# A change to a kernel

A Trainium2 kernel in raw Bass for eight cores. Each change is traced through the code before it is run; then its result is given, and at the end why.

## The inputs

From the reference program:

~~~python
kernel_name = 'mk_adaln_d1_jaxref_r8_c58ec4'
~~~

The reference program's inputs, by name, type and shape, before any split over the cores:

~~~text
L0_attn_x: float32 [8, 512, 128]
L0_attn_wq: float32 [1024, 128]
L0_attn_wk: float32 [1024, 128]
L0_attn_wv: float32 [1024, 128]
L0_attn_wo: float32 [128, 1024]
L0_ffn_g_shared: float32 [128]
L0_ffn_W1_s: float32 [2, 128, 512]
L0_ffn_b1_s: float32 [2, 512]
L0_ffn_W2_s: float32 [2, 512, 128]
L0_ffn_b2_s: float32 [2, 128]
L0_ffn_g_routed: float32 [128]
L0_ffn_W1_r: float32 [8, 128, 512]
L0_ffn_b1_r: float32 [8, 512]
L0_ffn_W2_r: float32 [8, 512, 128]
L0_ffn_b2_r: float32 [8, 128]
L0_ffn_centroids: float32 [128, 8]
L0_c: float32 [8, 128]
L0_wmod: float32 [128, 768]
~~~

## The kernel

This version passes the check below. Parts that the changes do not touch are left out, as marked.

~~~python
from contextlib import ExitStack
import concourse.bass as bass
from concourse import mybir
F32 = mybir.dt.float32
F32R = mybir.dt.float32r
ACT = mybir.ActivationFunctionType
ALU = mybir.AluOpType
AX = mybir.AxisListType
CORES = 8
P = 128
SEQ, C = 512, 128
CHUNKS, DH = 16, 64
PAIRS = CHUNKS // 2
GT = SEQ // CHUNKS
NPOS = GT * CHUNKS
GROUPS = SEQ // GT
QUADS, GQ = SEQ // P, P // GT
IT = NPOS // P
KQ = GQ * IT
TILES = QUADS * KQ
E_S, E_R, HID = 2, 8, 512
E = E_S + E_R
HT = HID // P
TOPK = 2
EPS_LN = 1e-5
EPS_RMS = float(2.0 ** -23)
EULER = 2.718281828459045
RING_S, RING_T, RING_P = 3, 2, 6
RING_H, RING_G, RING_Y, RING_W = 2, 4, 3, 2
EARLY = 6
T_LAG = 5
QK_AT, V_AT, Y_AT = (0, 4, 8, 12), (3, 7, 11, 15), (12, 13, 14, 15)
PV_AT = (12, 13, 13, 14, 16, 16, 17, 17)
O_AT = 18
TAIL, LAST_TAIL = 32, 77
LAST = 97
HALF_SEQ = SEQ // 2
E_HALVED = E_S + 1
UNITS = ([(e, h, t, HALF_SEQ) for t in (0, HALF_SEQ) for e in range(E_HALVED) for h in range(HT)]
         + [(e, h, 0, SEQ) for e in range(E_HALVED, E) for h in range(HT)])
NU, NA = len(UNITS), E_HALVED * HT
MOD_AT, MOD_STEP, SPLIT_AT, WARM = 3, 2, 14, 20
A_AT = (67, 74, 75) + tuple(range(77, 97))
ROUTE_STEP = 13
W2_LAG, SEL, Y_LAG, END = 4, -3, 5, 9
GATES_AT = NA + 9
SUMS = 1 + E_R
LOW = 32
def end_of(s):
    return NA + (E_S + s) * HT - 1
def sum_of(e):
    return max(0, e - E_S + 1)
def chain(eng, sem):
    seen = [0]
    def link(ins):
        seen[0] += 1
        ins.then_inc(sem, 1)
        eng.wait_ge(sem, seen[0])
    return link
def program(nc, dram):
    with ExitStack() as ctx:
        sem = lambda name: ctx.enter_context(nc.semaphore(name))
        sb = lambda name, shape, dt=F32: ctx.enter_context(nc.sbuf_tensor("t_" + name, shape, dt))
        psum = lambda name: ctx.enter_context(nc.psum_tensor(name, [P, 512], F32))
        ident, lower = sb("ident", [P, P]), sb("lower", [P, E_R, E_R])
        x, hT = sb("x", [P, QUADS, C]), sb("hT", [P, QUADS, P])
        mod = sb("mod", [P, 4, C])
        modT = sb("modT", [P, 3])
        unH, unL = sb("unH", [P, SEQ], F32R), sb("unL", [P, SEQ], F32R)
        wq, wk, wv, wo = (sb(name, [P, CHUNKS * DH]) for name in ("wq", "wk", "wv", "wo"))
# ... lines 71 to 76 left out
        wmod = raw[:].rearrange("p r k n -> p (r k n)")[:, 0:6 * C]
        stats, mv, rstd = sb("stats", [P, 6]), sb("mv", [P, QUADS, 2]), sb("rstd", [P, QUADS])
        sign, signT = sb("sign", [P, 2, C]), sb("signT", [P, 1])
        Q, KH, KL = (sb(name, [P, 2, GQ, NPOS], F32R) for name in ("Q", "KH", "KL"))
        V = sb("V", [P, 2, GQ, IT, DH])
        prob = sb("prob", [P, RING_P, NPOS])
        PT = sb("PT", [P, GQ, IT, NPOS])
        O = sb("O", [P, PAIRS, P])
# ... lines 85 to 87 left out
        euler, minus_half = sb("euler", [P, E_R]), sb("minus_half", [P, 1])
# ... lines 89 to 92 left out
        GH, GL = KH[:, 0], KL[:, 0]
        part, acc = PT[:, 1, 0:3, :], PT[:, 1, 3, :]
        w_late = {"w1H": Q[:, 0], "w1L": Q[:, 1], "w2H": KH[:, 1], "w2L": KL[:, 1]}
        def weights(name, e):
            return w_early[name][:, e, :] if e < EARLY else w_late[name][:, e - EARLY, :]
        bank_s = [psum("bank_s%d" % i) for i in range(RING_S)]
        bank_t = [psum("bank_t%d" % i) for i in range(RING_T)]
        bank_o, bank_qkv, bank_yu = psum("bank_o"), psum("bank_qkv"), psum("bank_yu")
        VW = IT * DH
        ps_y, ps_u = bank_yu[:, 0:C], bank_yu[:, C:2 * C]
        first_qk = (bank_qkv, bank_s[0], bank_s[1], bank_s[2])
        first_v = (bank_yu, bank_t[1], bank_t[0], bank_o)
        ps_mod, ps_modT, ps_z = bank_yu, bank_t[1][:, VW:VW + 3], (bank_o, bank_t[0], bank_t[0], bank_t[0])
        bank_h, bank_y = (bank_s[0], bank_s[1]), (bank_t[0], bank_t[1], bank_o)
        bank_g, bank_x, bank_back = (bank_qkv, bank_s[2]), bank_yu, (bank_yu, bank_s[0])
        c_loaded, small_loaded = sem("c_loaded"), sem("small_loaded")
        wmod_loaded = [sem("wmod_loaded%d" % i) for i in range(2)]
        x_loaded = [sem("x_loaded%d" % q) for q in range(QUADS)]
        wk_loaded = [sem("wk_loaded%d" % i) for i in range(2)]
        wq_loaded, wv_loaded, wo_loaded = sem("wq_loaded"), sem("wv_loaded"), sem("wo_loaded")
        expert_loaded = [sem("expert_loaded%d" % i) for i in range(RING_W)]
        const_ready, exp_c, silu_ready, modT_done, modT_ready, mod_done, mod_out, wq_ready, wo_ready = map(sem, (
            "const_ready", "exp_c", "silu_ready", "modT_done", "modT_ready", "mod_done", "mod_out", "wq_ready",
            "wo_ready"))
        mv_ready, rstd_ready, z_ready, zT_done, h_ready = map(sem, (
            "mv_ready", "rstd_ready", "z_ready", "zT_done", "h_ready"))
        qk_done, part_hi, part_lo, k_copied, v_done, v_ready = map(sem, (
            "qk_done", "part_hi", "part_lo", "k_copied", "v_done", "v_ready"))
        s_done, max_done, exp_done, rden_done, p_scaled, t_done, t_out, pv_done, o_dve, o_act, y_done = map(sem, (
            "s_done", "max_done", "exp_done", "rden_done", "p_scaled", "t_done", "t_out", "pv_done", "o_dve", "o_act",
            "y_done"))
        x_new, mv2_ready, rstd2_ready, u_ready, ms_ready, rr_ready, un_ready, x_out = map(sem, (
            "x_new", "mv2_ready", "rstd2_ready", "u_ready", "ms_ready", "rr_ready", "un_ready", "x_out"))
        unT_done, un_hi, un_lo, logit_done, logit_out, score_exp, cent_ready = map(sem, (
# ... lines 127 to 133 left out
        HALF = (slice(0, DH), slice(DH, P))
        def wait(eng, s, count):
            if count > 0:
                eng.wait_ge(s, count)
        def by_group(rows, bank):
            return bank[rows, :].rearrange("p (c g t) -> p c g t", c=4, g=GQ)
        def into_groups(buf, rows, par, half, odd):
            v = buf[rows, par, :, :].rearrange("p g (c o t) -> p o c g t", o=2, t=GT)
            return v[:, odd, 4 * half:4 * half + 4]
        def o_half(m, p, odd):
            slot = (2 * p + m) % GQ
            return (O[HALF[odd], :, slot * GT:(slot + 1) * GT],
                    bank_o[HALF[m], :].rearrange("p (c o t) -> p o c t", o=2, t=GT)[:, odd])
        def qk_bank(quad, f):
            return first_qk[f] if quad == 0 else bank_qkv
        def v_bank(quad, slot):
            return (first_v[slot] if quad == 0 else bank_qkv)[:, 0:VW]
        def tail_quad(k, offset):
            if k == LAST_TAIL + offset:
                return QUADS - 1
            q, r = divmod(k - TAIL - offset, KQ)
            return q if r == 0 and 0 <= q < QUADS - 1 else None
        def units_at(k):
            return [A_AT.index(k)] if k in A_AT else []
        def g_buffer(u):
            return prob[:, (TILES + u % RING_G) % RING_P, 0:UNITS[u][3]]
        LATE_UNITS = range(len(A_AT), NU + END)
        def pe_qk(pe, quad, f):
            w, half = (wk, wq)[f // 2], f % 2
            if quad == 0:
                pe.wait_ge(*((wk_loaded[f], 16) if f < 2 else (wq_ready, 1)))
            else:
                pe.wait_ge(v_ready, GQ * quad + f)
            pe.wait_ge(h_ready, quad + 1)
            for c in range(4):
                pair = 4 * half + c
                mm = pe.matmul(qk_bank(quad, f)[:, c * P:(c + 1) * P], w[:, pair * P:(pair + 1) * P], hT[:, quad, :],
                               start=True, stop=True)
            mm.then_inc(qk_done, 1)
        def pe_v(pe, quad, slot):
            if quad == 0 and slot == 0:
                pe.wait_ge(wv_loaded, 16)
            if quad == 0 and slot == 2:
                pe.wait_ge(h_ready, QUADS)
            if quad:
                pe.wait_ge(part_lo, 2 * (4 * quad + slot) + 2)
            rows = wv[:].rearrange("p (a c d) -> p c a d", c=4, d=DH)
            for c in range(4):
                mm = pe.matmul(v_bank(quad, slot)[c * GT:(c + 1) * GT, :], hT[:, quad, slot * GT:(slot + 1) * GT],
                               rows[:, c], start=True, stop=True, tile_position=(0, c * GT))
            mm.then_inc(v_done, 1)
        def pe_slot(pe, k):
            if k < TILES:
                quad, kq = divmod(k, KQ)
                par, slot, i = quad % 2, kq // IT, k % IT
                if kq == 0:
                    pe.wait_ge(part_lo, 8 * (quad + 1))
                    pe.wait_ge(k_copied, 64 * (quad + 1))
                wait(pe, exp_done, k - RING_S + 1)
                for part in (KH, KL):
                    mm = pe.matmul(bank_s[k % RING_S][:], Q[:, par, slot, i * P:(i + 1) * P], part[:, par, slot, :],
                                   start=(part is KH), stop=(part is KL))
                mm.then_inc(s_done, 1)
                if quad + 1 < QUADS and kq in V_AT:
                    pe_v(pe, quad + 1, V_AT.index(kq))
            kt = k - T_LAG
            if 0 <= kt < TILES:
                pe.wait_ge(p_scaled, kt + 1)
                wait(pe, t_out, kt - RING_T + 1)
                for a in range(IT):
                    mm = pe.transpose(bank_t[kt % RING_T][:, a * P:(a + 1) * P],
                                      prob[:, kt % RING_P, a * P:(a + 1) * P], ident[:])
                mm.then_inc(t_done, 1)
            for j, at in enumerate(PV_AT):
                p, r = divmod(k - at, 8)
                if r == 0 and 0 <= p < GROUPS // 2:
                    pe_pv(pe, p, j)
            quad, kq = divmod(k, KQ)
            if quad + 1 < QUADS and kq in QK_AT:
                pe_qk(pe, quad + 1, QK_AT.index(kq))
            quad, kq = k // KQ - 1, k % KQ
            if kq in Y_AT and 0 <= quad < QUADS:
                if kq == Y_AT[0]:
                    pe.wait_ge(o_dve, 4 * (quad + 1))
                    pe.wait_ge(o_act, 4 * (quad + 1))
                    wait(pe, logit_out, quad)
                    pe.wait_ge(wo_ready, 2)
                done = 2 * Y_AT.index(kq)
                for c in range(done, done + 2) if quad < QUADS - 1 else range(PAIRS) if done == 0 else ():
                    mm = pe.matmul(ps_y, O[:, c, :], wo[:, c * C:(c + 1) * C], start=(c == 0), stop=(c == PAIRS - 1),
                                   skip_group_check=True)
                if kq == Y_AT[-1 if quad < QUADS - 1 else 0]:
                    mm.then_inc(y_done, 1)
            quad = tail_quad(k, 6)
            if quad is not None:
                pe.wait_ge(un_ready, quad + 1)
                wait(pe, logit_out, quad)
                pe.transpose(ps_u, unq[:], ident[:]).then_inc(unT_done, 1)
            quad = tail_quad(k, 9)
            if quad is not None:
                if quad == 0:
                    pe.wait_ge(cent_ready, 1)
                pe.wait_ge(un_lo, quad + 1)
                cols = slice(quad * P, (quad + 1) * P)
                for n, (un, ce) in enumerate(((unH, centH), (unL, centH), (unH, centL))):
                    mm = pe.matmul(ps_u[:, 0:E_R], un[:, cols], ce[:], start=(n == 0), stop=(n == 2),
                                   skip_group_check=True)
                mm.then_inc(logit_done, 1)
            for u in units_at(k):
                pe_unit(pe, u)
# ... lines 244 to 258 left out
        def pe_unit(pe, u):
# ... lines 260 to 278 left out
            for s in range(1, SUMS):
                if u == end_of(s) - SEL:
# ... lines 281 to 283 left out
                    wait(pe, gate_out, s - 2)
                    pe.matmul(bank_g[s % 2][:], sel[:, s - 1, :], gT[:], start=True, stop=True).then_inc(gate_done, 1)
            v = u - W2_LAG
            if 0 <= v < NU:
# ... lines 288 to 301 left out
                for n_pass, (w, g) in enumerate((("w2H", GH), ("w2H", GL), ("w2L", GH))):
                    mm = pe.matmul(bank_y[s % RING_Y][:, t0:t0 + n], weights(w, e)[:, h * P:(h + 1) * P],
                                   g[:, v % RING_G, 0:n], start=bool(first and n_pass == 0),
                                   stop=bool(closes and n_pass == 2), skip_group_check=True)
                mm.then_inc(w2_done, 1)
        def back_at(q):
            return bank_back[q // 2][:, q % 2 * P:(q % 2 + 1) * P]
        def pe_back(pe):
# ... lines 310 to 317 left out
            for q in range(QUADS):
                mm = pe.matmul(back_at(q), last[:, q * P:(q + 1) * P], ident[:], start=False, stop=True,
                               is_transpose=True, skip_group_check=True)
                if q % 2:
                    mm.then_inc(back_done, 1)
        def act_qk(act, quad, f):
            for odd in range(2):
                act.wait_ge(qk_done, 4 * quad + f + 1)
                act.activation(into_groups((KH, Q)[f // 2], HALF[0], quad % 2, f % 2, odd),
                               by_group(HALF[odd], qk_bank(quad, f)), ACT.Copy).then_inc(part_hi, 1)
        def act_slot(act, k):
            if k < TILES:
                act.wait_ge(max_done, k + 1)
                wait(act, t_done, k - RING_P + 1)
                r = k % RING_P
                act.activation(prob[:, r, :], bank_s[k % RING_S][:], ACT.Exp, bias=nmax[:, r:r + 1],
                               accum_out=den[:, r:r + 1]).then_inc(exp_done, 1)
                quad, kq = divmod(k, KQ)
                if quad + 1 < QUADS and kq in QK_AT:
                    act_qk(act, quad + 1, QK_AT.index(kq))
            kt = k - T_LAG
            if 0 <= kt < TILES:
                g, i = divmod(kt, IT)
                act.wait_ge(t_done, kt + 1)
                if i == 0:
                    wait(act, pv_done, g // 2 - 1)
                act.activation(PT[:, g % GQ, :, i * P:(i + 1) * P],
                               bank_t[kt % RING_T][:].rearrange("p (a q) -> p a q", a=IT), ACT.Copy).then_inc(t_out, 1)
            p, r = divmod(k - O_AT, 8)
            if r == 0 and 0 <= p < GROUPS // 2:
                act.wait_ge(pv_done, p + 1)
                wait(act, y_done, p // 2)
                for odd in range(2):
                    o, sums = o_half(1, p, odd)
                    act.activation(o, sums, ACT.Copy).then_inc(o_act, 1)
            quad = tail_quad(k, 3)
            if quad is not None:
                act.wait_ge(u_ready, quad + 1)
                act.activation(sq[:], uq[:], ACT.Square, accum_out=ms[:]).then_inc(ms_ready, 1)
            quad = tail_quad(k, 7)
            if quad is not None:
                act.wait_ge(unT_done, quad + 1)
                act.activation(unH[:, quad * P:(quad + 1) * P], ps_u, ACT.Copy).then_inc(un_hi, 1)
            if k == TILES + 1:
                act.preload_act_table_set("gelu_and_others")
            for u in units_at(k):
                act_unit(act, u)
        def act_unit(act, u):
# ... lines 366 to 375 left out
            if 0 <= v < NU:
# ... lines 377 to 380 left out
                act.wait_ge(g_ready, v + 1)
                act.activation(GH[:, v % RING_G, 0:n], g_buffer(v), ACT.Copy).then_inc(g_hi, 1)
            if u == GATES_AT + 1:
                act.wait_ge(gT_done, 1)
                act.wait_ge(gT_zero, 1)
                act.activation(gT[0:E_R, :], bank_x[0:E_R, :], ACT.Copy).then_inc(gT_hi, 1)
        def dve_qk(dve, quad, f, odd):
            dve.wait_ge(part_hi, 2 * (4 * quad + f) + odd + 1)
            hi, lo = ((KH, KL), (Q, Q))[f // 2]
            dve.tensor_tensor(into_groups(lo, HALF[f // 2], quad % 2, f % 2, odd), by_group(HALF[odd], qk_bank(quad, f)),
                              into_groups(hi, HALF[0], quad % 2, f % 2, odd), ALU.subtract).then_inc(part_lo, 1)
        def dve_v(dve, quad, slot):
            dve.wait_ge(v_done, GQ * quad + slot + 1)
            wait(dve, pv_done, 2 * (quad - 2) + slot // 2 + 1)
            dve.tensor_copy(V[:, quad % 2, slot, :, :], v_bank(quad, slot).rearrange("p (a d) -> p a d", d=DH)
                            ).then_inc(v_ready, 1)
        def dve_slot(dve, link, k):
            if k < TILES:
                r = k % RING_P
                dve.wait_ge(s_done, k + 1)
                dve.tensor_reduce(nmax[:, r:r + 1], bank_s[k % RING_S][:], AX.X, ALU.max, negate=True
                                  ).then_inc(max_done, 1)
            if 1 <= k <= TILES:
                r = (k - 1) % RING_P
                dve.wait_ge(exp_done, k)
                dve.reciprocal(rden[:, r:r + 1], den[:, r:r + 1]).then_inc(rden_done, 1)
            quad, kq = divmod(k - 1, KQ)
            if 1 <= quad + 1 < QUADS and kq in QK_AT:
                for odd in range(2):
                    dve_qk(dve, quad + 1, QK_AT.index(kq), odd)
            quad, kq = divmod(k, KQ)
            if quad + 1 < QUADS and kq in V_AT:
                dve_v(dve, quad + 1, V_AT.index(kq))
            p, r = divmod(k - O_AT, 8)
            if r == 0 and 0 <= p < GROUPS // 2:
                dve.wait_ge(pv_done, p + 1)
                wait(dve, y_done, p // 2)
                for odd in range(2):
                    o, sums = o_half(0, p, odd)
                    dve.tensor_copy(o, sums).then_inc(o_dve, 1)
            dve_tail(dve, link, k)
            for u in units_at(k):
                dve_unit(dve, u)
        def dve_mod(dve, link, step):
            g, gc = mod[:, 0:4:3, :], modT[:, 2:3]
            if step == 0:
                dve.wait_ge(mod_out, 2)
                dve.tensor_scalar(sign[:], g, 0.0, 2.0, ALU.is_ge, ALU.mult)
                link(dve.tensor_scalar(signT[:], gc, 0.0, 2.0, ALU.is_ge, ALU.mult))
# ... lines 430 to 440 left out
            if step in (6, 7):
                if step == 6:
                    dve.wait_ge(wo_loaded, 16)
                w = wo[:].rearrange("p (a c) -> p a c", c=C)[:, (step - 6) * PAIRS // 2:(step - 5) * PAIRS // 2]
                dve.tensor_tensor(w, w, mod[:, 0, :].unsqueeze(1).to_broadcast([P, PAIRS // 2, C]), ALU.mult
                                  ).then_inc(wo_ready, 1)
        def dve_tail(dve, link, k):
            quad = tail_quad(k, 0)
            if quad is not None:
                dve.wait_ge(y_done, quad + 1)
                wait(dve, x_out, quad)
                dve.tensor_tensor(xq[:], ps_y, x[:, quad, :], ALU.add).then_inc(x_new, 1)
                dve.wait_ge(x_new, quad + 1)
                link(dve.bn_stats(stats[:], xq[:]))
# ... lines 455 to 545 left out
        def split_link(ins):
            pool_links[0](ins)
        def pool_slot(pool, k):
# ... lines 549 to 555 left out
            if quad is not None:
                pool.wait_ge(mv2_ready, quad + 1)
                pool_links[0](pool.tensor_scalar(rstd2[:], mv2[:, 1:2], EPS_LN, 1.0, ALU.add, ALU.mult))
                pool.tensor_tensor(rstd2[:], rstd2[:], minus_half[:], ALU.pow).then_inc(rstd2_ready, 1)
            quad = tail_quad(k, 4)
            if quad is not None:
                pool.wait_ge(ms_ready, quad + 1)
                pool_links[0](pool.tensor_scalar(rr[:], ms[:], C * EPS_RMS, 1.0, ALU.add, ALU.mult))
                pool.tensor_tensor(rr[:], rr[:], minus_half[:], ALU.pow).then_inc(rr_ready, 1)
                pool_links[0](pool.tensor_tensor(gu[:], uq[:], mod[:, 3, :], ALU.mult))
                pool.tensor_tensor(x[:, quad, :], xq[:], gu[:], ALU.add).then_inc(x_out, 1)
            quad = tail_quad(k, 11)
            if quad is not None:
                pool.wait_ge(logit_out, quad + 1)
                pool.tensor_tensor(score[:, quad, :], euler[:], neg_logit[:, quad, :], ALU.pow).then_inc(score_exp, 1)
            if k in SPLIT_SLOTS:
                split_step(pool, SPLIT_SLOTS.index(k))
        SPLIT_SLOTS = list(range(LAST))[SPLIT_AT::2][:5 * EARLY]
        def load_expert(eng, e):
            w1, w2, i = ("w1s", "w2s", e) if e < E_S else ("w1r", "w2r", e - E_S)
            done = expert_loaded[e % RING_W]
            eng.dma_start(raw[:, e % RING_W, 0, :], dram[w1][i]).then_inc(done, 16)
            eng.dma_start(raw[:, e % RING_W, 1, :].rearrange("p (h c) -> p h c", h=HT),
                          dram[w2][i].rearrange("(h p) c -> p h c", p=P)).then_inc(done, 16)
        def copy_keys(sp, quad):
            for half in range(2):
                for buf, ready in ((KH, part_hi), (KL, part_lo)):
                    sp.wait_ge(ready, 2 * (4 * quad + half) + 2)
                    cols = slice(8 * half * GT, 8 * (half + 1) * GT)
                    sp.dma_start(buf[HALF[1], quad % 2, :, cols].bitcast(F32),
                                 buf[HALF[0], quad % 2, :, cols].bitcast(F32)).then_inc(k_copied, 16)
        block = ctx.enter_context(nc.Block())
        @block.sync
        def _(sp):
            xr = dram["x"].rearrange("(q p) c -> p q c", p=P)
            sp.dma_start(x[:, 0, :], xr[:, 0, :]).then_inc(x_loaded[0], 16)
            sp.dma_start(wmod[:, 0:2 * C], dram["wmod"][:, 0:2 * C]).then_inc(wmod_loaded[0], 16)
            for i in range(2):
                cols = slice(i * 4 * P, (i + 1) * 4 * P)
                sp.dma_start(wk[:, cols], dram["wkT"][:, cols]).then_inc(wk_loaded[i], 16)
            sp.dma_start(wq[:], dram["wqT"]).then_inc(wq_loaded, 16)
            sp.dma_start(wv[:], dram["wvT"]).then_inc(wv_loaded, 16)
            sp.dma_start(wmod[:, 2 * C:], dram["wmod"][:, 2 * C:]).then_inc(wmod_loaded[1], 16)
            for name, t in (("cent", cent), ("g2", g2), ("b1", b1), ("b2T", b2T)):
                sp.dma_start(t[:], dram[name]).then_inc(small_loaded, 16)
            sp.dma_start(wo[:], dram["woT"]).then_inc(wo_loaded, 16)
            copy_keys(sp, 0)
            sp.wait_ge(mod_done, 2)
            for e in range(RING_W):
                load_expert(sp, e)
            nxt = RING_W
            for quad in range(1, QUADS):
                copy_keys(sp, quad)
                if quad == QUADS - 2:
                    sp.wait_ge(w_split, 2 * (nxt - RING_W + 1))
                    load_expert(sp, nxt)
                    nxt += 1
            for e in range(nxt, E):
                sp.wait_ge(w_split, 2 * (e - RING_W + 1))
                load_expert(sp, e)
            out = dram["out"].rearrange("(q p) c -> p q c", p=P)
            for i in range(2):
                half = slice(i * QUADS // 2, (i + 1) * QUADS // 2)
                sp.wait_ge(res_ready, i + 1)
                sp.dma_start(out[:, half, :], x[:, half, :]).then_inc(stored, 16)
            sp.wait_ge(stored, 32)
        @block.tensor
        def _(pe):
            pe.wait_ge(const_ready, 1)
            for i in range(WARM):
                pe.transpose(bank_s[0][:, 0:P], ident[:], ident[:])
            pe.wait_ge(wmod_loaded[0], 16)
            pe.wait_ge(z_ready, 1)
            pe.transpose(ps_z[0][:, 0:P], hT[:, 0, :], ident[:]).then_inc(zT_done, 1)
            pe.wait_ge(silu_ready, 1)
            for k in range(2):
                mm = pe.matmul(ps_modT[:, k:k + 1], wmod[:, k * C:(k + 1) * C], sc[:], start=True, stop=True)
            mm.then_inc(modT_done, 1)
            for f in range(4):
                pe_qk(pe, 0, f)
                if f == 1:
                    for q in range(1, QUADS):
                        pe.wait_ge(z_ready, q + 1)
                        mm = pe.transpose(ps_z[q][:, q * P:(q + 1) * P], hT[:, q, :], ident[:])
                    mm.then_inc(zT_done, 1)
            for slot in range(GQ):
                pe_v(pe, 0, slot)
            for k in range(LAST):
                pe_slot(pe, k)
                if k == MOD_AT:
                    pe.wait_ge(wmod_loaded[1], 16)
                    pe.wait_ge(silu_ready, 2)
                    pe.wait_ge(v_ready, 1)
                    pe.matmul(ps_mod[:], scB[:], wmod[:, 2 * C:6 * C], start=True, stop=True).then_inc(mod_done, 1)
                if k == MOD_AT + MOD_STEP:
                    pe.wait_ge(mod_out, 1)
                    pe.matmul(ps_mod[:, 0:1], wmod[:, 5 * C:6 * C], sc[:], start=True, stop=True).then_inc(mod_done, 1)
            for u in LATE_UNITS:
                pe_unit(pe, u)
            pe_back(pe)
        @block.scalar
        def _(act):
            act.preload_act_table_set("exp_and_others")
            act.dma_start(cT[:], dram["cT"]).then_inc(c_loaded, 16)
            xr = dram["x"].rearrange("(q p) c -> p q c", p=P)
            for q in range(1, QUADS):
                act.dma_start(x[:, q, :], xr[:, q, :]).then_inc(x_loaded[q], 16)
            act.wait_ge(c_loaded, 16)
            act.activation(ec[:], cT[:], ACT.Exp, scale=-1.0).then_inc(exp_c, 1)
            act.wait_ge(modT_ready, 1)
            for q in range(QUADS):
                act.wait_ge(zT_done, min(q, 1) + 1)
                act.activation(hT[:, q, :], ps_z[q][:, q * P:(q + 1) * P], ACT.Identity, scale=modT[:, 1:2],
                               bias=modT[:, 0:1]).then_inc(h_ready, 1)
                if q == 0:
                    for f in range(2):
                        act_qk(act, 0, f)
            for f in range(2, 4):
                act_qk(act, 0, f)
            for k in range(LAST):
                act_slot(act, k)
                if k == MOD_AT:
                    act.wait_ge(mod_done, 1)
                    act.activation(mod[:].rearrange("p k c -> p (k c)"), ps_mod[:], ACT.Copy).then_inc(mod_out, 1)
                if k == MOD_AT + MOD_STEP:
                    act.wait_ge(mod_done, 2)
                    act.activation(modT[:, 2:3], ps_mod[:, 0:1], ACT.Copy).then_inc(mod_out, 1)
            for u in LATE_UNITS:
                act_unit(act, u)
        @block.vector
        def _(dve):
            link = chain(dve, dve_chain)
            def statistics(q):
                dve.wait_ge(x_loaded[q], 16)
                wait(dve, mv_ready, q)
                link(dve.bn_stats(stats[:], x[:, q, :]))
                dve.bn_aggr(mv[:, q, :], stats[:]).then_inc(mv_ready, 1)
            def normalized(q):
                dve.wait_ge(mv_ready, q + 1)
                dve.wait_ge(rstd_ready, q + 1)
                dve.tensor_scalar(hT[:, q, :], x[:, q, :], mv[:, q, 0:1], rstd[:, q:q + 1], ALU.subtract, ALU.mult
                                  ).then_inc(z_ready, 1)
            statistics(0)
            dve.wait_ge(exp_c, 1)
            link(dve.tensor_scalar(ec[:], ec[:], 1.0, None, ALU.add))
            link(dve.reciprocal(ec[:], ec[:]))
            dve.tensor_tensor(sc[:], ec[:], cT[:], ALU.mult).then_inc(silu_ready, 1)
            normalized(0)
            dve.wait_ge(modT_done, 1)
            dve.tensor_copy(modT[:, 0:1], ps_modT[:, 0:1])
            dve.tensor_scalar(modT[:, 1:2], ps_modT[:, 1:2], 1.0, None, ALU.add).then_inc(modT_ready, 1)
            for q in range(1, QUADS):
                statistics(q)
            dve.wait_ge(silu_ready, 1)
            dve.tensor_copy(scB[:], sc[:].to_broadcast([P, P])).then_inc(silu_ready, 1)
            for q in range(1, QUADS):
                normalized(q)
            for f in range(4):
                for odd in range(2):
                    dve_qk(dve, 0, f, odd)
            for slot in range(GQ):
                dve_v(dve, 0, slot)
            for k in range(LAST):
                dve_slot(dve, link, k)
                if 0 <= k - MOD_AT - MOD_STEP - 1 < 8:
                    dve_mod(dve, link, k - MOD_AT - MOD_STEP - 1)
                if k == MOD_AT + 12:
                    dve.wait_ge(small_loaded, 64)
                    link(dve.tensor_copy(centH[:], cent[:]))
                    dve.tensor_tensor(centL[:], cent[:], centH[:], ALU.subtract).then_inc(cent_ready, 1)
                    dve.tensor_tensor(b2s[:], b2T[:, 0:1], b2T[:, 1:2], ALU.add)
                    dve.wait_ge(const_ready, 1)
                    dve.tensor_scalar(gT[:].rearrange("p (q c) -> p q c", q=QUADS),
                                      ident[:].unsqueeze(1).to_broadcast([P, QUADS, P]), 0.0, None, ALU.mult
                                      ).then_inc(gT_zero, 1)
                    dve.tensor_tensor(sel[:], ident[:, 0:E_R].unsqueeze(2).to_broadcast([P, E_R, P]),
                                      ident[:, LOW:LOW + E_R].unsqueeze(2).to_broadcast([P, E_R, P]), ALU.add
                                      ).then_inc(sel_ready, 1)
            for u in LATE_UNITS:
                dve_unit(dve, u)
            for i in range(2):
                half = slice(i * QUADS // 2, (i + 1) * QUADS // 2)
                dve.wait_ge(back_done, i + 1)
                dve.tensor_tensor(x[:, half, :], bank_back[i][:, 0:HALF_SEQ].rearrange(
                    "p (q c) -> p q c", c=C), x[:, half, :], ALU.add).then_inc(res_ready, 1)
        @block.gpsimd
        def _(pool):
            link = chain(pool, pool_chain)
            pool_links.append(link)
            link(pool.memset(ident[:], 0.0))
            pool.affine_select(out=ident[:], in_=ident[:], compare_op=ALU.not_equal, fill=1.0, base=0,
                               pattern=[[-1, P]], channel_multiplier=1).then_inc(const_ready, 1)
            link(pool.memset(minus_half[:], -0.5))
            for q in range(QUADS):
                pool.wait_ge(mv_ready, q + 1)
                link(pool.tensor_scalar(rstd[:, q:q + 1], mv[:, q, 1:2], EPS_LN, 1.0, ALU.add, ALU.mult))
                pool.tensor_tensor(rstd[:, q:q + 1], rstd[:, q:q + 1], minus_half[:], ALU.pow).then_inc(rstd_ready, 1)
            pool.wait_ge(wq_loaded, 16)
            pool.tensor_scalar(wq[:], wq[:], float(DH) ** -0.5, 1.0, ALU.mult, ALU.mult).then_inc(wq_ready, 1)
            link(pool.memset(lower[:], 1.0))
            pool.affine_select(out=lower[:], in_=lower[:], compare_op=ALU.is_gt, fill=0.0, base=0,
                               pattern=[[1, E_R], [-1, E_R]], channel_multiplier=0)
            pool.memset(euler[:], EULER)
            for k in range(LAST):
                pool_slot(pool, k)
            for i in range(5 * EARLY, 5 * E):
                split_step(pool, i)
            for s in range(1, SUMS - 1):
                pool.wait_ge(y_gated, s + 1)
                wait(pool, acc_done, s - 1)
                first = part[:, 0, :] if s == 1 else acc
                pool.tensor_tensor(acc, first, part[:, s % 3, :], ALU.add).then_inc(acc_done, 1)
def kernel(L0_attn_x, L0_attn_wq, L0_attn_wk, L0_attn_wv, L0_attn_wo, L0_ffn_g_shared, L0_ffn_W1_s, L0_ffn_b1_s,
           L0_ffn_W2_s, L0_ffn_b2_s, L0_ffn_g_routed, L0_ffn_W1_r, L0_ffn_b1_r, L0_ffn_W2_r, L0_ffn_b2_r,
# ... lines 770 to 788 left out
    dram = {k[:-5]: nc.dram_tensor(k, v.shape, F32, kind="ExternalInput").ap() for k, v in maps[0].items()}
    dram["out"] = nc.dram_tensor("out_dram", (SEQ, C), F32, kind="ExternalOutput").ap()
# ... lines 791 to 794 left out
~~~

## The check

Each version is built for the chip and then run in the instruction-level simulator with its race detector on. The run must end, and the outputs must be finite and agree with the reference within bounds. A version can fail by a data race, a semaphore race, a deadlock, NaN or inf, wrong values, a read of memory that it has not written, or a refusal by the build. The simulator fills memory that was never written with NaN and refuses most reads of bytes that still belong to an earlier tile.

## Change 1, to the kernel above

~~~diff
--- before.py
+++ after.py
@@ -23,6 +23,7 @@
 HT = HID // P
 TOPK = 2
 EPS_LN = 1e-5
+SCALE = float(DH) ** -0.5
 EPS_RMS = float(2.0 ** -23)
 EULER = 2.718281828459045
 RING_S, RING_T, RING_P = 3, 2, 6
@@ -30,6 +31,7 @@
 EARLY = 6
 T_LAG = 5
 QK_AT, V_AT, Y_AT = (0, 4, 8, 12), (3, 7, 11, 15), (12, 13, 14, 15)
+FIRST_V_AT = 1
 PV_AT = (12, 13, 13, 14, 16, 16, 17, 17)
 O_AT = 18
 TAIL, LAST_TAIL = 32, 77
@@ -100,24 +102,25 @@
         bank_o, bank_qkv, bank_yu = psum("bank_o"), psum("bank_qkv"), psum("bank_yu")
         VW = IT * DH
         ps_y, ps_u = bank_yu[:, 0:C], bank_yu[:, C:2 * C]
-        first_qk = (bank_qkv, bank_s[0], bank_s[1], bank_s[2])
-        first_v = (bank_yu, bank_t[1], bank_t[0], bank_o)
-        ps_mod, ps_modT, ps_z = bank_yu, bank_t[1][:, VW:VW + 3], (bank_o, bank_t[0], bank_t[0], bank_t[0])
+        first_k = (bank_s[0], bank_t[0], bank_t[1], bank_qkv)
+        first_q = (bank_yu, bank_s[2])
+        first_v = (bank_o[:, 0:VW], bank_o[:, VW:2 * VW], bank_t[1][:, 0:VW], bank_t[1][:, VW:2 * VW])
+        ps_mod, ps_modT, ps_z = bank_yu, bank_s[1][:, 0:2], bank_o
         bank_h, bank_y = (bank_s[0], bank_s[1]), (bank_t[0], bank_t[1], bank_o)
         bank_g, bank_x, bank_back = (bank_qkv, bank_s[2]), bank_yu, (bank_yu, bank_s[0])
         c_loaded, small_loaded = sem("c_loaded"), sem("small_loaded")
         wmod_loaded = [sem("wmod_loaded%d" % i) for i in range(2)]
-        x_loaded = [sem("x_loaded%d" % q) for q in range(QUADS)]
+        x_loaded = [sem("x_loaded%d" % i) for i in range(2)]
         wk_loaded = [sem("wk_loaded%d" % i) for i in range(2)]
-        wq_loaded, wv_loaded, wo_loaded = sem("wq_loaded"), sem("wv_loaded"), sem("wo_loaded")
+        wq_loaded = [sem("wq_loaded%d" % i) for i in range(2)]
+        wv_loaded, wo_loaded = sem("wv_loaded"), sem("wo_loaded")
         expert_loaded = [sem("expert_loaded%d" % i) for i in range(RING_W)]
-        const_ready, exp_c, silu_ready, modT_done, modT_ready, mod_done, mod_out, wq_ready, wo_ready = map(sem, (
-            "const_ready", "exp_c", "silu_ready", "modT_done", "modT_ready", "mod_done", "mod_out", "wq_ready",
-            "wo_ready"))
+        const_ready, exp_c, silu_ready, modT_done, modT_ready, mod_done, mod_out, wo_ready = map(sem, (
+            "const_ready", "exp_c", "silu_ready", "modT_done", "modT_ready", "mod_done", "mod_out", "wo_ready"))
         mv_ready, rstd_ready, z_ready, zT_done, h_ready = map(sem, (
             "mv_ready", "rstd_ready", "z_ready", "zT_done", "h_ready"))
-        qk_done, part_hi, part_lo, k_copied, v_done, v_ready = map(sem, (
-            "qk_done", "part_hi", "part_lo", "k_copied", "v_done", "v_ready"))
+        first_k_done, qk_done, part_hi, part_lo, k_copied, v_done, v_ready = map(sem, (
+            "first_k_done", "qk_done", "part_hi", "part_lo", "k_copied", "v_done", "v_ready"))
         s_done, max_done, exp_done, rden_done, p_scaled, t_done, t_out, pv_done, o_dve, o_act, y_done = map(sem, (
             "s_done", "max_done", "exp_done", "rden_done", "p_scaled", "t_done", "t_out", "pv_done", "o_dve", "o_act",
             "y_done"))
@@ -145,9 +148,9 @@
             return (O[HALF[odd], :, slot * GT:(slot + 1) * GT],
                     bank_o[HALF[m], :].rearrange("p (c o t) -> p o c t", o=2, t=GT)[:, odd])
         def qk_bank(quad, f):
-            return first_qk[f] if quad == 0 else bank_qkv
+            return first_q[f - 2] if quad == 0 else bank_qkv
         def v_bank(quad, slot):
-            return (first_v[slot] if quad == 0 else bank_qkv)[:, 0:VW]
+            return first_v[slot] if quad == 0 else bank_qkv[:, 0:VW]
         def tail_quad(k, offset):
             if k == LAST_TAIL + offset:
                 return QUADS - 1
@@ -158,11 +161,21 @@
         def g_buffer(u):
             return prob[:, (TILES + u % RING_G) % RING_P, 0:UNITS[u][3]]
         LATE_UNITS = range(len(A_AT), NU + END)
+        def pe_first_k(pe, n):
+            half, odd = divmod(n, 2)
+            if odd == 0:
+                pe.wait_ge(wk_loaded[half], 16)
+            pe.wait_ge(h_ready, 1)
+            for c in range(4):
+                chunk = 2 * (4 * half + c) + odd
+                twice = wk[:, chunk * DH:(chunk + 1) * DH].unsqueeze(1).to_broadcast([P, 2, DH])
+                mm = pe.matmul(first_k[n][:, c * P:(c + 1) * P], twice, hT[:, 0, :], start=True, stop=True)
+            mm.then_inc(first_k_done, 1)
         def pe_qk(pe, quad, f):
             w, half = (wk, wq)[f // 2], f % 2
             if quad == 0:
-                pe.wait_ge(*((wk_loaded[f], 16) if f < 2 else (wq_ready, 1)))
-            else:
+                pe.wait_ge(wq_loaded[half], 16)
+            elif quad > 1 or f:
                 pe.wait_ge(v_ready, GQ * quad + f)
             pe.wait_ge(h_ready, quad + 1)
             for c in range(4):
@@ -173,7 +186,6 @@
         def pe_v(pe, quad, slot):
             if quad == 0 and slot == 0:
                 pe.wait_ge(wv_loaded, 16)
-            if quad == 0 and slot == 2:
                 pe.wait_ge(h_ready, QUADS)
             if quad:
                 pe.wait_ge(part_lo, 2 * (4 * quad + slot) + 2)
@@ -186,14 +198,21 @@
             if k < TILES:
                 quad, kq = divmod(k, KQ)
                 par, slot, i = quad % 2, kq // IT, k % IT
-                if kq == 0:
+                if k == 0:
+                    pe.wait_ge(part_lo, 6)
+                if k == 2:
+                    pe.wait_ge(part_lo, 8)
+                if quad and kq == 0:
                     pe.wait_ge(part_lo, 8 * (quad + 1))
-                    pe.wait_ge(k_copied, 64 * (quad + 1))
+                    pe.wait_ge(k_copied, 64 * quad)
                 wait(pe, exp_done, k - RING_S + 1)
                 for part in (KH, KL):
                     mm = pe.matmul(bank_s[k % RING_S][:], Q[:, par, slot, i * P:(i + 1) * P], part[:, par, slot, :],
                                    start=(part is KH), stop=(part is KL))
                 mm.then_inc(s_done, 1)
+                if k == FIRST_V_AT:
+                    for v in range(GQ):
+                        pe_v(pe, 0, v)
                 if quad + 1 < QUADS and kq in V_AT:
                     pe_v(pe, quad + 1, V_AT.index(kq))
             kt = k - T_LAG
@@ -322,9 +341,14 @@
                     mm.then_inc(back_done, 1)
         def act_qk(act, quad, f):
             for odd in range(2):
-                act.wait_ge(qk_done, 4 * quad + f + 1)
+                act.wait_ge(qk_done, 4 * quad + f - 1)
                 act.activation(into_groups((KH, Q)[f // 2], HALF[0], quad % 2, f % 2, odd),
-                               by_group(HALF[odd], qk_bank(quad, f)), ACT.Copy).then_inc(part_hi, 1)
+                               by_group(HALF[odd], qk_bank(quad, f)), ACT.Copy, scale=(1.0, SCALE)[f // 2]
+                               ).then_inc(part_hi, 1)
+        def act_first_k(act, n):
+            act.wait_ge(first_k_done, n + 1)
+            act.activation(into_groups(KH, slice(0, P), 0, *divmod(n, 2)), by_group(slice(0, P), first_k[n]), ACT.Copy
+                           ).then_inc(part_hi, 1)
         def act_slot(act, k):
             if k < TILES:
                 act.wait_ge(max_done, k + 1)
@@ -387,8 +411,14 @@
         def dve_qk(dve, quad, f, odd):
             dve.wait_ge(part_hi, 2 * (4 * quad + f) + odd + 1)
             hi, lo = ((KH, KL), (Q, Q))[f // 2]
-            dve.tensor_tensor(into_groups(lo, HALF[f // 2], quad % 2, f % 2, odd), by_group(HALF[odd], qk_bank(quad, f)),
-                              into_groups(hi, HALF[0], quad % 2, f % 2, odd), ALU.subtract).then_inc(part_lo, 1)
+            dve.scalar_tensor_tensor(
+                out=into_groups(lo, HALF[f // 2], quad % 2, f % 2, odd), in0=by_group(HALF[odd], qk_bank(quad, f)),
+                scalar=(1.0, SCALE)[f // 2], in1=into_groups(hi, HALF[0], quad % 2, f % 2, odd), op0=ALU.mult,
+                op1=ALU.subtract).then_inc(part_lo, 1)
+        def dve_first_k(dve, n):
+            dve.wait_ge(part_hi, n + 1)
+            dve.tensor_tensor(into_groups(KL, slice(0, P), 0, *divmod(n, 2)), by_group(slice(0, P), first_k[n]),
+                              into_groups(KH, slice(0, P), 0, *divmod(n, 2)), ALU.subtract).then_inc(part_lo, 1)
         def dve_v(dve, quad, slot):
             dve.wait_ge(v_done, GQ * quad + slot + 1)
             wait(dve, pv_done, 2 * (quad - 2) + slot // 2 + 1)
@@ -409,6 +439,9 @@
                 for odd in range(2):
                     dve_qk(dve, quad + 1, QK_AT.index(kq), odd)
             quad, kq = divmod(k, KQ)
+            if k == FIRST_V_AT:
+                for v in range(GQ):
+                    dve_v(dve, 0, v)
             if quad + 1 < QUADS and kq in V_AT:
                 dve_v(dve, quad + 1, V_AT.index(kq))
             p, r = divmod(k - O_AT, 8)
@@ -589,17 +622,18 @@
         def _(sp):
             xr = dram["x"].rearrange("(q p) c -> p q c", p=P)
             sp.dma_start(x[:, 0, :], xr[:, 0, :]).then_inc(x_loaded[0], 16)
-            sp.dma_start(wmod[:, 0:2 * C], dram["wmod"][:, 0:2 * C]).then_inc(wmod_loaded[0], 16)
             for i in range(2):
                 cols = slice(i * 4 * P, (i + 1) * 4 * P)
                 sp.dma_start(wk[:, cols], dram["wkT"][:, cols]).then_inc(wk_loaded[i], 16)
-            sp.dma_start(wq[:], dram["wqT"]).then_inc(wq_loaded, 16)
+            sp.dma_start(x[:, 1:QUADS, :], xr[:, 1:QUADS, :]).then_inc(x_loaded[1], 16)
+            for i in range(2):
+                cols = slice(i * 4 * P, (i + 1) * 4 * P)
+                sp.dma_start(wq[:, cols], dram["wqT"][:, cols]).then_inc(wq_loaded[i], 16)
             sp.dma_start(wv[:], dram["wvT"]).then_inc(wv_loaded, 16)
             sp.dma_start(wmod[:, 2 * C:], dram["wmod"][:, 2 * C:]).then_inc(wmod_loaded[1], 16)
             for name, t in (("cent", cent), ("g2", g2), ("b1", b1), ("b2T", b2T)):
                 sp.dma_start(t[:], dram[name]).then_inc(small_loaded, 16)
             sp.dma_start(wo[:], dram["woT"]).then_inc(wo_loaded, 16)
-            copy_keys(sp, 0)
             sp.wait_ge(mod_done, 2)
             for e in range(RING_W):
                 load_expert(sp, e)
@@ -626,20 +660,19 @@
                 pe.transpose(bank_s[0][:, 0:P], ident[:], ident[:])
             pe.wait_ge(wmod_loaded[0], 16)
             pe.wait_ge(z_ready, 1)
-            pe.transpose(ps_z[0][:, 0:P], hT[:, 0, :], ident[:]).then_inc(zT_done, 1)
+            pe.transpose(ps_z[:, 0:P], hT[:, 0, :], ident[:]).then_inc(zT_done, 1)
             pe.wait_ge(silu_ready, 1)
             for k in range(2):
                 mm = pe.matmul(ps_modT[:, k:k + 1], wmod[:, k * C:(k + 1) * C], sc[:], start=True, stop=True)
             mm.then_inc(modT_done, 1)
-            for f in range(4):
+            for n in range(4):
+                pe_first_k(pe, n)
+            for f in range(2, 4):
                 pe_qk(pe, 0, f)
-                if f == 1:
-                    for q in range(1, QUADS):
-                        pe.wait_ge(z_ready, q + 1)
-                        mm = pe.transpose(ps_z[q][:, q * P:(q + 1) * P], hT[:, q, :], ident[:])
-                    mm.then_inc(zT_done, 1)
-            for slot in range(GQ):
-                pe_v(pe, 0, slot)
+            pe.wait_ge(z_ready, QUADS)
+            for q in range(1, QUADS):
+                mm = pe.transpose(ps_z[:, q * P:(q + 1) * P], hT[:, q, :], ident[:])
+            mm.then_inc(zT_done, 1)
             for k in range(LAST):
                 pe_slot(pe, k)
                 if k == MOD_AT:
@@ -657,21 +690,19 @@
         def _(act):
             act.preload_act_table_set("exp_and_others")
             act.dma_start(cT[:], dram["cT"]).then_inc(c_loaded, 16)
-            xr = dram["x"].rearrange("(q p) c -> p q c", p=P)
-            for q in range(1, QUADS):
-                act.dma_start(x[:, q, :], xr[:, q, :]).then_inc(x_loaded[q], 16)
+            act.dma_start(wmod[:, 0:2 * C], dram["wmod"][:, 0:2 * C]).then_inc(wmod_loaded[0], 16)
             act.wait_ge(c_loaded, 16)
             act.activation(ec[:], cT[:], ACT.Exp, scale=-1.0).then_inc(exp_c, 1)
             act.wait_ge(modT_ready, 1)
             for q in range(QUADS):
                 act.wait_ge(zT_done, min(q, 1) + 1)
-                act.activation(hT[:, q, :], ps_z[q][:, q * P:(q + 1) * P], ACT.Identity, scale=modT[:, 1:2],
+                act.activation(hT[:, q, :], ps_z[:, q * P:(q + 1) * P], ACT.Identity, scale=modT[:, 1:2],
                                bias=modT[:, 0:1]).then_inc(h_ready, 1)
                 if q == 0:
-                    for f in range(2):
-                        act_qk(act, 0, f)
-            for f in range(2, 4):
-                act_qk(act, 0, f)
+                    for n in range(4):
+                        act_first_k(act, n)
+                    act_qk(act, 0, 2)
+            act_qk(act, 0, 3)
             for k in range(LAST):
                 act_slot(act, k)
                 if k == MOD_AT:
@@ -686,21 +717,18 @@
         def _(dve):
             link = chain(dve, dve_chain)
             def statistics(q):
-                dve.wait_ge(x_loaded[q], 16)
+                dve.wait_ge(x_loaded[min(q, 1)], 16)
                 wait(dve, mv_ready, q)
                 link(dve.bn_stats(stats[:], x[:, q, :]))
                 dve.bn_aggr(mv[:, q, :], stats[:]).then_inc(mv_ready, 1)
-            def normalized(q):
-                dve.wait_ge(mv_ready, q + 1)
-                dve.wait_ge(rstd_ready, q + 1)
-                dve.tensor_scalar(hT[:, q, :], x[:, q, :], mv[:, q, 0:1], rstd[:, q:q + 1], ALU.subtract, ALU.mult
-                                  ).then_inc(z_ready, 1)
             statistics(0)
             dve.wait_ge(exp_c, 1)
             link(dve.tensor_scalar(ec[:], ec[:], 1.0, None, ALU.add))
             link(dve.reciprocal(ec[:], ec[:]))
             dve.tensor_tensor(sc[:], ec[:], cT[:], ALU.mult).then_inc(silu_ready, 1)
-            normalized(0)
+            dve.wait_ge(rstd_ready, 1)
+            dve.tensor_scalar(hT[:, 0, :], x[:, 0, :], mv[:, 0, 0:1], rstd[:, 0:1], ALU.subtract, ALU.mult
+                              ).then_inc(z_ready, 1)
             dve.wait_ge(modT_done, 1)
             dve.tensor_copy(modT[:, 0:1], ps_modT[:, 0:1])
             dve.tensor_scalar(modT[:, 1:2], ps_modT[:, 1:2], 1.0, None, ALU.add).then_inc(modT_ready, 1)
@@ -708,13 +736,11 @@
                 statistics(q)
             dve.wait_ge(silu_ready, 1)
             dve.tensor_copy(scB[:], sc[:].to_broadcast([P, P])).then_inc(silu_ready, 1)
-            for q in range(1, QUADS):
-                normalized(q)
-            for f in range(4):
+            for n in range(4):
+                dve_first_k(dve, n)
+            for f in range(2, 4):
                 for odd in range(2):
                     dve_qk(dve, 0, f, odd)
-            for slot in range(GQ):
-                dve_v(dve, 0, slot)
             for k in range(LAST):
                 dve_slot(dve, link, k)
                 if 0 <= k - MOD_AT - MOD_STEP - 1 < 8:
@@ -746,12 +772,15 @@
             pool.affine_select(out=ident[:], in_=ident[:], compare_op=ALU.not_equal, fill=1.0, base=0,
                                pattern=[[-1, P]], channel_multiplier=1).then_inc(const_ready, 1)
             link(pool.memset(minus_half[:], -0.5))
-            for q in range(QUADS):
-                pool.wait_ge(mv_ready, q + 1)
-                link(pool.tensor_scalar(rstd[:, q:q + 1], mv[:, q, 1:2], EPS_LN, 1.0, ALU.add, ALU.mult))
-                pool.tensor_tensor(rstd[:, q:q + 1], rstd[:, q:q + 1], minus_half[:], ALU.pow).then_inc(rstd_ready, 1)
-            pool.wait_ge(wq_loaded, 16)
-            pool.tensor_scalar(wq[:], wq[:], float(DH) ** -0.5, 1.0, ALU.mult, ALU.mult).then_inc(wq_ready, 1)
+            for first, last in ((0, 1), (1, QUADS)):
+                pool.wait_ge(mv_ready, last)
+                link(pool.tensor_scalar(rstd[:, first:last], mv[:, first:last, 1], EPS_LN, 1.0, ALU.add, ALU.mult))
+                pool.tensor_tensor(rstd[:, first:last], rstd[:, first:last],
+                                   minus_half[:].to_broadcast([P, last - first]), ALU.pow).then_inc(rstd_ready, 1)
+            pool.wait_ge(rstd_ready, 2)
+            for q in range(1, QUADS):
+                pool.tensor_scalar(hT[:, q, :], x[:, q, :], mv[:, q, 0:1], rstd[:, q:q + 1], ALU.subtract, ALU.mult
+                                   ).then_inc(z_ready, 1)
             link(pool.memset(lower[:], 1.0))
             pool.affine_select(out=lower[:], in_=lower[:], compare_op=ALU.is_gt, fill=0.0, base=0,
                                pattern=[[1, E_R], [-1, E_R]], channel_multiplier=0)
~~~

### Trace

1. The diff, in order.
 - Constants: `SCALE` = 64^-0.5 = 0.125 and `FIRST_V_AT` = 1.
 - Banks: `first_k` = s0, t0, t1, qkv. `first_q` = yu, s2. `first_v` = two 256-column halves of `bank_o`, then two of `bank_t[1]`. `ps_modT` is in s1 and `ps_z` in `bank_o`.
 - Semaphores: two `x_loaded`, two `wq_loaded`, new `first_k_done`, no `wq_ready`.
 - PE: `pe_first_k` is new, `pe_qk`/`pe_v` waits change, `pe_slot` has staged `part_lo` waits, and the first V moves to k=1.
 - ACT: `act_first_k`, a scale in `act_qk`, reordered prologue.
 - DVE: `scalar_tensor_tensor` in `dve_qk`, `dve_first_k`, V copies at k=1.
 - SP/ACT queues: loads are regrouped and `copy_keys(sp, 0)` is removed.
 - Pool: batched rstd, normalisation for q=1..3, and no wq scaling.

2. K values. `chunk = 2 * (4 * half + c) + odd` picks the same 64 columns that pair `4*half+c` formerly put on `HALF[odd]`. The doubled operand puts that chunk on both partition halves. `into_groups(KH, slice(0, P), 0, *divmod(n, 2))` gives [128,4,4,32], matching `by_group(slice(0, P), first_k[n])`. Both halves of KH and KL are therefore written by ACT and DVE, which replaces the DMA copy of quad 0. The stationary operand takes 2×64 = 128 columns with a step of 0 in a later dim; dim 0 still steps partitions, as the Trainium skill's SBUF page requires. Nothing printed makes it illegal.

3. Q values. hi = round(0.125·q) by ACT, and lo = 0.125·q − hi by DVE. For K the scalar is 1.0. in0 is in PSUM and in1 in SBUF, so only one tensor input comes from PSUM and there is no pair of SBUF inputs. Values hold.

4. Do the counters still add up? `part_hi`: first K gives 1..4, f=2 gives 5,6 and f=3 gives 7,8. `dve_qk(0,2)` waits 5,6 and `dve_qk(0,3)` waits 7,8. `part_lo` ends at 8. `qk_done`: quad 0 gives 1,2, and `4*quad+f-1` is 1,2 for f=2,3 and 3 for quad 1 f=0. A middle one, quad 2 f=1, is 8: 2+4+2 = 8. `k_copied`: quad 1 waits 64, quad 3 waits 192, and there are 3 copies of 64. All agree. Quad 2 copies need PE work issued after PE's wait for 64, so the counts do not mix.

5. Does tile 0 read unwritten Q? Half 0 fills columns 0..255 and half 1 fills 256..511. Tiles 0 and 1 read columns 0:128 and 128:256, covered by `part_lo` 6. Tile 2 reads 256:384 behind `part_lo` 8, the same wait that frees `bank_s[2]` from `first_q[1]`. All K is in at `part_lo` 4. Closed.

6. Pool normalisation. `z_ready` has two incrementing engines. Pool waits `mv_ready` 4, which DVE reaches only after `dve.wait_ge(modT_done, 1)`, which PE gives after `pe.wait_ge(z_ready, 1)`. The first wait can thus be met only by DVE. x[:,1:4] is covered by `x_loaded[1]` through `mv_ready`. rstd is covered by `pool.wait_ge(rstd_ready, 2)`. DVE's dropped `mv_ready` wait follows from `rstd_ready` 1. Closed.

7. Deadlock in the prologue? ACT does h(0), four first K, qk(0,2), then waits `zT_done` 2. PE needs only `wq_loaded`, `h_ready` 1 and `z_ready` 4 for that. Pool needs `mv_ready` 4, which DVE issues before `dve_first_k`. Then ACT qk(0,3) gives `part_hi` 8. SP no longer waits on quad 0 and reaches `mod_done` 2, which PE gives in slots 3 and 6. No cycle.

8. Bank reuse in the prologue. `bank_o` columns 128:512 are transposed after PE has passed `h_ready` 1, so ACT's read of columns 0:128 is over. `bank_s[1]` was read by DVE before `modT_ready`. `bank_qkv` is rewritten by `pe_qk(1,0)` at k=0 without a `v_ready` wait, but `pe.wait_ge(part_lo, 6)` covers `first_k[3]`. At k=3 `bank_yu` is free by the same wait. `bank_t[0]` and `bank_t[1]` were read by `part_lo` 4. Closed.

9. First V at k=1. PE runs `for v in range(GQ): pe_v(pe, 0, v)`. Slot 0 waits `wv_loaded` and `h_ready` 4; slots 1, 2 and 3 wait for nothing. Slot 0 writes `bank_o[:, 0:VW]` and ends with `mm.then_inc(v_done, 1)`; slot 1 at once writes `bank_o[:, VW:2 * VW]`. DVE's `dve_v(dve, 0, 0)` waits `v_done` ≥ 1 and reads `v_bank(0,0)` = `bank_o[:, 0:256]` on all 128 partitions. Slot 1 writes partitions 0..127 of that same 2 KiB bank.

10. Does anything order the slot 1 write and the slot 0 read? PE's next wait on `v_ready` is at k=3 (`MOD_AT`), after all four slots. DVE's read needs `v_done` 1 only, not 2. Before it, DVE passes `exp_done` 1 and `dve_qk(1,0)`, which needs `part_hi` 9 and 10 and hence `qk_done` 3. PE gave that in slot 0, before V. So no edge exists in either direction. The bytes are disjoint, but the Trainium skill's PSUM page says TensorE writing and VectorE reading one bank × quadrant at once is a collision whatever the columns, and asks for guarding by bank.

11. Can they meet in time? DVE arrives after exp(0), ACT's two qk copies and its own two. PE in that span does four matmuls, S(1), and then four fp32 matmuls of 256 columns per slot. Both run to a few microseconds, so overlap is plausible but not certain. The same pattern repeats in `bank_t[1]`: slot 3 is written while DVE may read slot 2 at `v_done` 3. In the version before, the four slots were in four different banks, so this exposure is new.

12. Later uses. `pe_qk(1,1)` at k=4 waits `v_ready` 5, so every first V copy is done before transposes use `bank_t[1]` at k=6 and before `bank_o` is used from k=12. `pe_pv` and `dve_unit` are left out. `pe_v(1,0)` waits `part_lo` 10, given by `dve_qk(1,0)` before the DVE V copies. No deadlock.

13. Weighing. Values, counts and progress hold. The one fault found is the unordered PE write and DVE read in one bank, first at `bank_o` slots 1 and 0 in k=1, then in `bank_t[1]`. If the check looks only at bytes, the version passes; by the bank rule it fails as a PSUM bank conflict. The forecast is a race, with real doubt.

Verdict before the run: it fails with a data race (chance of passing: 45 in 100).

### Result

The version was refused by the build.

~~~text
AssertionError: matmul: the stationary operand (lhsT) lowers to [[1024, 128], [0, 2], [1, 64]], which must be a [K, M] pattern with exactly one free dimension (got 3 dims including the partition dim); slice or rearrange lhsT so its free dims merge (the compiler back end: "RHS AP can only have one free dimension")
  line 820, in kernel: program(nc, dram)
  line 656, in program: @block.tensor
  line 669, in _: pe_first_k(pe, n)
  line 172, in pe_first_k: mm = pe.matmul(first_k[n][:, c * P:(c + 1) * P], twice, hT[:, 0, :], start=True, stop=True)
~~~

## Trying a fix

The message speaks of `lhsT` in the call inside `pe_first_k`. Its pattern `[[1024, 128], [0, 2], [1, 64]]` is 128 partitions with a row of CHUNKS * DH = 1024 elements, then two copies at step 0, then the DH = 64 columns of one chunk. The added `to_broadcast([P, 2, DH])` makes the pair 0, 2. A step of 0 and a step of 1 cannot merge, so two free dimensions remain where the build allows one. Step 2 of the trace took this operand as legal. A repair has to put the same product on both partition halves with a plain stationary operand. Two matmuls of 64 columns do so, one per entry of `HALF`, placed by their output slices as `pe_v` places its own outputs. A doubled copy of `wk` would cost a buffer and another wait. No other printed matmul has a repeated stationary operand.

~~~diff
--- before.py
+++ after.py
@@ -169,6 +169,7 @@
             for c in range(4):
                 chunk = 2 * (4 * half + c) + odd
-                twice = wk[:, chunk * DH:(chunk + 1) * DH].unsqueeze(1).to_broadcast([P, 2, DH])
-                mm = pe.matmul(first_k[n][:, c * P:(c + 1) * P], twice, hT[:, 0, :], start=True, stop=True)
+                for m in range(2):
+                    mm = pe.matmul(first_k[n][HALF[m], c * P:(c + 1) * P], wk[:, chunk * DH:(chunk + 1) * DH],
+                                   hT[:, 0, :], start=True, stop=True, tile_position=(0, m * DH))
             mm.then_inc(first_k_done, 1)
         def pe_qk(pe, quad, f):
~~~

Each stationary operand is now [128, 64] with one free dimension, and both halves of every bank in `first_k` are filled. The two column tiles write different quadrants, and nothing accumulates across them. `first_k_done` still rises once per `n`, on the last matmul. The remaining risk is the fault of trace steps 9 and 10, which the refusal hid: slot 1 of the first V may be written while DVE reads slot 0 in the same bank. That keeps the odds moderate. Chance of passing: 62 in 100.

The patched version was refused by the build.

~~~text
AssertionError: scalar_tensor_tensor: in1 lowers to [[4096, 64], [64, 4], [512, 4], [1, 32]], which has 3 free dimensions of more than one element; the compiler back end takes at most two besides the partition dimension (contiguous dimensions merge: slice or rearrange the operand so that they do, or issue one scalar_tensor_tensor per outer index) (the compiler back end: "ScalarTensorTensor instruction requires 2D or 3D inputs")
  line 821, in kernel: program(nc, dram)
  line 717, in program: @block.vector
  line 744, in _: dve_qk(dve, 0, f, odd)
  line 415, in dve_qk: dve.scalar_tensor_tensor(
~~~

### A second try, on top of the first

The matmul refusal is gone and a second one that it hid now shows, in `dve_qk`. `in1` comes from `into_groups`: rows of 2 * GQ * NPOS = 4096 elements, DH = 64 partitions, then four chunks at step 2 * GT = 64, four groups at step NPOS = 512 and 32 positions at step 1. No two of these merge, so three free dimensions remain where `scalar_tensor_tensor` takes two. The `out` view has the same form; the replaced `tensor_tensor` took it. The change set this off by fusing the scale. A repair must keep the factor and split the access: one instruction per group, with `part_lo` raised only by the last. No other printed `scalar_tensor_tensor` exists. The bank fault of trace steps 9 and 10 is closed as well: each odd first V slot waits until its bank's even slot is copied.

~~~diff
--- before.py
+++ after.py
@@ -189,4 +189,6 @@
                 pe.wait_ge(wv_loaded, 16)
                 pe.wait_ge(h_ready, QUADS)
+            if quad == 0 and slot % 2:
+                pe.wait_ge(v_ready, slot)
             if quad:
                 pe.wait_ge(part_lo, 2 * (4 * quad + slot) + 2)
@@ -413,8 +415,10 @@
             dve.wait_ge(part_hi, 2 * (4 * quad + f) + odd + 1)
             hi, lo = ((KH, KL), (Q, Q))[f // 2]
-            dve.scalar_tensor_tensor(
-                out=into_groups(lo, HALF[f // 2], quad % 2, f % 2, odd), in0=by_group(HALF[odd], qk_bank(quad, f)),
-                scalar=(1.0, SCALE)[f // 2], in1=into_groups(hi, HALF[0], quad % 2, f % 2, odd), op0=ALU.mult,
-                op1=ALU.subtract).then_inc(part_lo, 1)
+            for g in range(GQ):
+                ins = dve.scalar_tensor_tensor(
+                    out=into_groups(lo, HALF[f // 2], quad % 2, f % 2, odd)[:, :, g],
+                    in0=by_group(HALF[odd], qk_bank(quad, f))[:, :, g], scalar=(1.0, SCALE)[f // 2],
+                    in1=into_groups(hi, HALF[0], quad % 2, f % 2, odd)[:, :, g], op0=ALU.mult, op1=ALU.subtract)
+            ins.then_inc(part_lo, 1)
         def dve_first_k(dve, n):
             dve.wait_ge(part_hi, n + 1)
~~~

Indexing the group leaves two free dimensions, steps 64 and 1 in `out` and `in1`, and four instructions cover the same 512 columns. `part_lo` still ends at 8 per quad. The new waits ask `v_ready` for 1 and 3, which DVE gives from `v_done` 1 and 3; what DVE needs before them PE issued earlier, `s_done` 2 and `qk_done` 3, so no cycle closes. The risk is a further refusal or an unprinted reader of `bank_o` or `bank_t[1]`. Chance of passing: 77 in 100.

The patched version passed the check.

The run confirms that both operand forms now pass the build and that the values and counts hold in the simulator; the patched version was not run on a chip. The patch cures both refusals. Each `dve_qk` is now four instructions, and at k=1 PE gives up writing slots 1 and 3 while DVE copies slots 0 and 2. No run tested those two `v_ready` waits alone; the PSUM bank rule asks for such an order. The second try says that a repair must split the access, which is too strict: K needs no factor, and with `wq` scaled by Pool as before, `tensor_tensor` could have stayed. That would give up the fused scale.

## Why change 1 failed

Two rules decide this case, and both come from the build's messages. Outside `perf_mode=DoubleRow`, a matmul's stationary operand must lower to exactly one free dimension. An operand of `scalar_tensor_tensor` may have at most two free dimensions of more than one element once contiguous ones have merged. The build stopped at the first, so the second showed only after the first was mended.

Two free dims of more than one element merge only where the outer step equals the inner step times the inner count. For the repeated chunk the outer step would have to be 64.

Before the change, `pe_qk` gave every K product a plain 128-column slice of `wk` and a DMA filled the second partition half, so no operand was repeated. `dve_qk` could use `tensor_tensor`, because Pool had already scaled `wq`, and the build accepts the view of `into_groups` in that instruction.

On a chip. The build refuses this version, so no program exists and nothing reaches a chip.

The trace in hindsight. Step 2 went wrong. It noted "a step of 0 in a later dim", tested only that dim 0 steps partitions, and closed with "Nothing printed makes it illegal". Writing out the lowered pattern would have shown a form that no printed matmul of the passing kernel uses for its stationary operand.

Step 3 missed the second refusal. It weighed where `in0` and `in1` lie and what the values are, but not how many free dims the views keep after the instruction was exchanged for another kind.

Step 13 then put a race above these certain refusals. The bank hazard of steps 9 to 11 follows from the code and the PSUM page, but it was not run in this version. The patched version does not have it: slot 1 waits for `v_ready` 1 and slot 3 for `v_ready` 3, so DVE has read the even slot before PE writes its bank again. The counts in steps 4 and 5 recount correctly. Step 7 has one wrong number: with `MOD_AT` 3 and `MOD_STEP` 2, PE raises `mod_done` in slots 3 and 5, not 3 and 6. Its finding of no cycle does not depend on that.

To carry over. When a change feeds a matmul's stationary operand through a new view, such as `unsqueeze` with `to_broadcast` or a `rearrange`, or gives an old view to another kind of instruction, write out its [step, count] list, merge what merges, and compare the free dims left with what that instruction takes: exactly one for the stationary operand of a matmul without DoubleRow, at most two for an operand of `scalar_tensor_tensor`.
